# A change to a kernel

A Trainium2 kernel in raw Bass. Each change is traced through the code before it is run; then its result is given, and at the end why.

## The inputs

From the reference program:

~~~python
kernel_name = 'mk_xattn_ffn_d1_seqx_r8_43a415'
~~~

The reference program's inputs, by name, type and shape:

~~~text
x: float32 [128, 64, 128]
ctx_1024: float32 [128, 64, 128]
L0_xattn_Wq: float32 [128, 128]
L0_xattn_bq: float32 [128]
L0_xattn_Wk: float32 [128, 128]
L0_xattn_bk: float32 [128]
L0_xattn_Wv: float32 [128, 128]
L0_xattn_bv: float32 [128]
L0_xattn_Wo: float32 [128, 128]
L0_xattn_bo: float32 [128]
L0_ffn_Wr: float32 [8, 128]
L0_ffn_br: float32 [8]
L0_ffn_W1: float32 [8, 512, 128]
L0_ffn_b1: float32 [8, 512]
L0_ffn_W2: float32 [8, 128, 512]
L0_ffn_b2: float32 [8, 128]
~~~

## The kernel

This version passes the check below. Parts that the changes do not touch are left out, as marked.

~~~python
import concourse.bass as bass
from concourse import mybir
from contextlib import ExitStack
import numpy as np
P = 128
D = 128
SEQ = 64
BATCH = 128
TOK = BATCH * SEQ
NT = TOK // P
GT = 4
NG = NT // GT
GW = GT * P
H = 16
DK = D // H
HP = H // 2
E = 8
F = 512
FC = F // P
CAP = TOK + P
NB = TOK // P + E
PADS = NB - TOK // P
ROWS = E * CAP + PADS * P
KR = 4
RW = 2 * D + 4
ID = 2 * D
EPS = 1e-5
SCALE = float(1.0 / np.sqrt(np.float32(DK)))
C_ID, C_TRI, C_ONE, C_OB, C_JM, C_PREF, C_BASE, C_LIM, C_BLK, C_EPS, C_END = np.cumsum(
# ... lines 30 to 53 left out
        self.it, self.r, self.ring = it, r, ring
        self.n = it * ring + r
    def back(self, k):
        q, r = divmod(self.r - k, self.ring)
        return Step(self.it + q if q else self.it, r, self.ring)
def need(eng, sem, value):
    if not isinstance(value, int) or value > 0:
        eng.wait_ge(sem, value)
def steps(eng, first, last, ring, body, peel=0, tail=0):
    lo = -(-max(first, peel) // ring)
    hi = (last - tail) // ring
    for n in range(first, lo * ring):
        body(Step(n // ring, n % ring, ring))
    if hi - lo > 1:
        with eng.Fori(lo, hi) as it:
            for r in range(ring):
                body(Step(it, r, ring))
    else:
        hi = lo
    for n in range(hi * ring, last):
        body(Step(n // ring, n % ring, ring))
def build(nc, x, ctxT, wq, wk, wv, wo, bq, bk, bv, bo, wr, br, w1, b1, w2, b2, con, pad, ids, out):
    f32, i32 = mybir.dt.float32, mybir.dt.int32
    ALU, ACT, AX = mybir.AluOpType, mybir.ActivationFunctionType, mybir.AxisListType
    x_v = x.rearrange("(t p) d -> p t d", p=P)
    rows = nc.dram_tensor("rows", (ROWS, RW), f32).ap()
    ctx = ExitStack()
    with ctx:
        def sb(name, *shape, dt=f32):
            return ctx.enter_context(nc.sbuf_tensor(name, list(shape), dt))
        def sem(name):
            return ctx.enter_context(nc.semaphore(name))
        def sems(name, n):
            return [sem(f"{name}{i}") for i in range(n)]
        X = sb("X", P, NT, D)
        BIG = sb("BIG", P, 3 * TOK)
        QT = BIG[:, 0:TOK]
        KT = BIG[:, TOK:2 * TOK]
        V = BIG[:, 2 * TOK:3 * TOK]
        C = sb("C", P, C_END)
        ident, tri, ones = C[:, C_ID:C_ID + P], C[:, C_TRI:C_TRI + P], C[:, C_ONE:C_ONE + P]
        WQ, WK, WV, WO = (sb(n, P, D) for n in ("WQ", "WK", "WV", "WO"))
        BV, BO = sb("BV", P, D), sb("BO", P, D)
        BQK = sb("BQK", P, 2)
        WR, BR = sb("WR", P, E), sb("BR", P, E)
        STAT = sb("STAT", P, GT, 6)
        MS = sb("MS", P, 4, GT)
        MV = sb("MV", P, 2, 2, GT)
        SD = sb("SD", P, 2, GT)
        RSTD = sb("RSTD", P, GT)
        QS = sb("QS", P, KR, P)
        KJ = sb("KJ", P, KR, 2, 4, SEQ)
        KM = sb("KM", P, KR, 2, H, SEQ)
        SB = sb("SB", P, 2, H * SEQ)
        MX = sb("MX", P, 2, H)
        PT = sb("PT", P, 2, HP, P)
        XN = SB[:].rearrange("p r (t d) -> p (r t) d", d=D)[:, 0:2 * GT, :].rearrange("p (r t) d -> p r t d", r=2)
        XNT = SB[:, 1, :].rearrange("p (r w) -> p r w", r=2)
        CT = PT[:, 0].rearrange("p (r a) d -> p r (a d)", r=2)
        VP = sb("VP", P, 2, 2, HP, 32)
        RD = sb("RD", P, P)
        OT = sb("OT", P, 2, P)
        def big(at, *shape):
            n = int(np.prod(shape))
            v = BIG[:, at:at + n]
            if len(shape) == 2:
                v = v.rearrange("p (a b) -> p a b", a=shape[0])
            if len(shape) == 3:
                v = v.rearrange("p (a b c) -> p a b c", a=shape[0], b=shape[1])
            return v, at + n
        at = 0
        RG, at = big(at, 2, GT, RW)
        X1T, at = big(at, 2, GW)
        LG, at = big(at, GT, E)
        TOP, at = big(at, GT)
        HOT, at = big(at, 2, GT, E)
        PREF, at = big(at, GT, E)
        BASE, at = big(at, GT + 1, E)
        POS, at = big(at, GT, E)
        DEST, at = big(at, GT)
        PADR, at = big(at, RW)
        CMP, at = big(at, NB * E)
        TE, at = big(at, 6, E)
        TB, at = big(at, 4, NB)
        W2, at = big(at, E, FC, D)
        B1, at = big(at, E, FC)
        B2, at = big(at, E, D)
        W1, at = big(at, 4, F)
        RT, at = big(at, 4, RW)
        XT, at = big(at, 2, P)
        HT, at = big(at, 2, F)
        YO, at = big(at, 4, D)
        assert at <= 3 * TOK
        IDS = sb("IDS", P, NT, dt=i32)
        DESTI = sb("DESTI", P, 2, GT, dt=i32)
        TABI = sb("TABI", 1, 2, NB, dt=i32)
        CNTI = sb("CNTI", 1, E, dt=i32)
        PS = ctx.enter_context(nc.psum_tensor("PS", [P, 8 * 512], f32))
        def bank(k, n=1):
            return PS[:, 512 * k:512 * (k + n)]
        con_in, con2_in, w2_in = sem("con_in"), sem("con2_in"), sem("w2_in")
        x_in, ct_in = sems("x_in", 2), sems("ct_in", 2)
        stat_done, mv_done, sd_done, rstd_done, xn_done = (sem(n) for n in ("stat_done", "mv_done", "sd_done", "rstd_done", "xn_done"))
# ... lines 157 to 161 left out
        qs_in, km_in = sems("qs_in", KR), sems("km_in", KR)
        kj_done, vp_done = sem("kj_done"), sem("vp_done")
        s_done, mx_done, sub_done, exp_done = (sem(n) for n in ("s_done", "mx_done", "sub_done", "exp_done"))
        pt_done, pt_ready, od_done, rd_done, ot_ready = (sem(n) for n in ("pt_done", "pt_ready", "od_done", "rd_done", "ot_ready"))
        wo_done, x1_done = sem("wo_done"), sem("x1_done")
        half_done, gap_done, half2, gap2 = (sem(n) for n in ("half_done", "gap_done", "half2", "gap2"))
        stat2, mv2, sd2, rstd2, xn2 = (sem(n) for n in ("stat2", "mv2", "sd2", "rstd2", "xn2"))
        x1c_done, id_done, xt2_done, x1t_ready = (sem(n) for n in ("x1c_done", "id_done", "xt2_done", "x1t_ready"))
        lg_done, lg_ready, top_done, eq_done, pref_done, best_done, hot_done = (
            sem(n) for n in ("lg_done", "lg_ready", "top_done", "eq_done", "pref_done", "best_done", "hot_done"))
        rank_done, base_step, pos_done, posm_done, dest_done, desti_done = (
            sem(n) for n in ("rank_done", "base_step", "pos_done", "posm_done", "dest_done", "desti_done"))
        base_carry = sem("base_carry")
        routed, sent = sems("routed", 2), sem("sent")
        padr_in, pads_out, pad_out = sem("padr_in"), sem("pads_out"), sem("pad_out")
        cnt_ready, tab_step, tab_ready = sem("cnt_ready"), sem("tab_step"), sem("tab_ready")
        rt_in, w1_in, y_out = sems("rt_in", 4), sems("w1_in", 4), sems("y_out", 4)
        bx_done, bxt_ready, h_done, hb_done, h_ready = (sem(n) for n in ("bx_done", "bxt_ready", "h_done", "hb_done", "h_ready"))
# ... lines 180 to 182 left out
        def _(sp):
            for dst, src in ((C[:], con), (WQ[:], wq), (WK[:], wk), (WV[:], wv), (BQK[:, 0:1], bq),
                             (BQK[:, 1:2], bk), (WO[:], wo), (BV[:], bv), (BO[:], bo), (WR[:], wr),
                             (BR[:], br), (IDS[:], ids)):
                sp.dma_start(dst, src).then_inc(con_in, 16)
            def load_group(s):
                def go(before):
                    if before:
                        sp.wait_ge(stat_done, s.n - 1)
                    sp.dma_start(X[:, bass.ds(s.n * GT, GT), :], x_v[:, bass.ds(s.n * GT, GT), :]).then_inc(x_in[s.r], 16)
                    if before:
                        sp.wait_ge(v_done, s.n - 1)
                        sp.wait_ge(k_done, s.n - 1)
                    sp.dma_start(CT[:, s.r, :], ctxT[:, bass.ds(s.n * GW, GW)]).then_inc(ct_in[s.r], 16)
                go(not isinstance(s.n, int) or s.n >= 2)
            steps(sp, 0, NG, 2, load_group, peel=2)
            sp.wait_ge(q_kept, NG)
            sp.wait_ge(zeroed, 2)
            def spread(s):
                need(sp, s_done, s.n - KR + 1)
                sp.dma_start(QS[:, s.r, :], QT[:, bass.ds(s.n * P, P)]).then_inc(qs_in[s.r], 16)
                sp.wait_ge(kj_done, s.n + 1)
                for g in range(4):
                    r = slice(32 * g, 32 * g + 32)
                    sp.dma_start(KM[r, s.r, :, 4 * g:4 * g + 4, :], KJ[r, s.r]).then_inc(km_in[s.r], 16)
            steps(sp, 0, NT, KR, spread, peel=4)
            sp.wait_ge(vp_done, NT)
            for r in range(KR):
                sp.wait_ge(qs_in[r], 16 * (NT // KR))
            sp.dma_start(PADR[:], pad).then_inc(padr_in, 16)
            sp.dma_start(W2[:], w2).then_inc(w2_in, 16)
            sp.dma_start(B1[:], b1).then_inc(w2_in, 16)
            sp.dma_start(B2[:], b2).then_inc(w2_in, 16)
            sp.wait_ge(padr_in, 16)
            for k in range(PADS):
                sp.dma_start(rows[E * CAP + k * P:E * CAP + (k + 1) * P, :], PADR[:]).then_inc(pads_out, 16)
            sp.wait_ge(cnt_ready, 1)
            for e in range(E):
                end = sp.value_load(CNTI[0:1, e:e + 1], min_val=0, max_val=ROWS - P)
                sp.dma_start(rows[bass.ds(end, P), :], PADR[:]).then_inc(pads_out, 16)
            sp.wait_ge(tab_ready, 1)
            sp.wait_ge(pads_out, 16 * (PADS + E))
            for r in range(2):
                sp.wait_ge(routed[r], 16 * GT * (NG // 2))
            def load_block(s):
                row = sp.value_load(TABI[0:1, 0, bass.ds(s.n, 1)], min_val=0, max_val=ROWS - P)
                ex = sp.value_load(TABI[0:1, 1, bass.ds(s.n, 1)], min_val=0, max_val=E - 1)
                need(sp, h_done, s.n - 3)
                sp.dma_start(W1[:, s.r, :], w1[:, bass.ds(ex * F, F)]).then_inc(w1_in[s.r], 16)
                need(sp, y_out[s.r], 16 * s.it)
                sp.dma_start(RT[:, s.r, :], rows[bass.ds(row, P), :]).then_inc(rt_in[s.r], 16)
            steps(sp, 0, NB, 4, load_block, peel=4)
        @block.gpsimd
        def _(pool):
# ... lines 237 to 267 left out
            def route(s):
                need(pool, routed[s.r], 16 * GT * s.it)
                nc.gpsimd.tensor_copy(RG[:, s.r, :, ID:ID + 1].bitcast(i32), IDS[:, bass.ds(s.n * GT, GT)].unsqueeze(2)).then_inc(id_done, 1)
                pool.wait_ge(id_done, s.n + 1)
                pool.wait_ge(desti_done, s.n + 1)
                pool.wait_ge(x1c_done, s.n + 1)
                pool.sem_inc(sent, 1)
                for t in range(GT):
                    nc.gpsimd.indirect_dma_start(
                        out=rows, out_offset=bass.IndirectOffsetOnAxis(ap=DESTI[:, s.r, t:t + 1], axis=0),
                        in_=RG[:, s.r, t, :], in_offset=None, bounds_check=last_row, oob_is_err=False).then_inc(routed[s.r], 16)
            pool.wait_ge(x1_done, NT)
            for r in range(KR):
                pool.wait_ge(qs_in[r], 16 * (NT // KR))
            steps(pool, 0, NG, 2, route, peel=2)
            def home(s):
                pool.wait_ge(yo_ready, s.n + 1)
                pool.sem_inc(sent, 1)
                nc.gpsimd.indirect_dma_start(
                    out=out, out_offset=bass.IndirectOffsetOnAxis(ap=RT[:, s.r, ID:ID + 1].bitcast(i32), axis=0),
                    in_=YO[:, s.r, :], in_offset=None, bounds_check=last_token, oob_is_err=False).then_inc(y_out[s.r], 16)
            steps(pool, 0, NB, 4, home)
            for r in range(4):
                pool.wait_ge(y_out[r], 16 * (NB // 4))
        @block.scalar
        def _(act):
            act.wait_ge(con_in, 16 * 12)
            def root(s, mv, sd, rstd):
                need(act, rstd, s.n - 1)
                act.wait_ge(mv, s.n + 1)
                nc.scalar.activation(SD[:, s.r, :], MV[:, s.r, 1, :], ACT.Sqrt, bias=C[:, C_EPS:C_EPS + 1]).then_inc(sd, 1)
            def keep(t):
                whole = not isinstance(t.n, int)
                if whole or t.n < NG:
                    root(t, mv_done, sd_done, rstd_done)
# ... lines 303 to 327 left out
            for r in range(KR):
                act.wait_ge(qs_in[r], 16 * (NT // KR))
            def stage3(t):
                whole = not isinstance(t.n, int)
                if whole or t.n < NG:
                    root(t, mv2, sd2, rstd2)
                if not whole and t.n < 1:
                    return
                s = t.back(1)
                need(act, routed[s.r], 16 * GT * s.it)
                nc.scalar.copy(RG[:, s.r, :, D:2 * D], X[:, bass.ds(s.n * GT, GT), :]).then_inc(x1c_done, 1)
                act.wait_ge(xt2_done, s.n + 1)
                need(act, lg_done, s.n - 1)
                nc.scalar.copy(X1T[:, s.r, :], bank(s.r)).then_inc(x1t_ready, 1)
            steps(act, 0, NG + 1, 2, stage3, peel=4, tail=1)
            def ffn(s):
                if not (isinstance(s.n, int) and s.n >= NB):
                    act.wait_ge(bx_done, s.n + 1)
# ... lines 346 to 349 left out
                b = s.back(1)
                act.wait_ge(hb_done, b.n + 1)
                nc.scalar.activation(HT[:, b.r % 2, :], HT[:, b.r % 2, :], ACT.Relu).then_inc(h_ready, 1)
            act.wait_ge(lg_done, NG)
            steps(act, 0, NB + 1, 4, ffn, peel=4, tail=1)
        @block.vector
        def _(dve):
            dve.wait_ge(con_in, 16 * 12)
            dve.wait_ge(bo_mm, 1)
            nc.vector.tensor_tensor(BO[:], bank(0)[:, 0:D], BO[:], ALU.add).then_inc(bo_ready, 1)
            def moments(src, s, stat, half, gap, mv, done):
                n = s.n
                need(dve, half, n)
                need(dve, mv, n)
                for t in range(GT):
                    last = nc.vector.bn_stats(STAT[:, t, :], src(t))
                last.then_inc(stat, 1)
                dve.wait_ge(stat, n + 1)
                m0, m1, v0, v1 = (STAT[:, :, k] for k in (1, 4, 2, 5))
                nc.vector.tensor_tensor(MS[:, 0, :], m0, m1, ALU.add)
                nc.vector.tensor_tensor(MS[:, 1, :], v0, v1, ALU.add)
                nc.vector.tensor_tensor(MS[:, 2, :], m0, m1, ALU.subtract).then_inc(half, 1)
                dve.wait_ge(half, n + 1)
                need(dve, done, n - 1)
                nc.vector.tensor_scalar(MV[:, s.r, 0, :], MS[:, 0, :], 0.5, None, ALU.mult)
                nc.vector.scalar_tensor_tensor(MS[:, 3, :], MS[:, 2, :], 0.25, MS[:, 2, :], ALU.mult, ALU.mult).then_inc(gap, 1)
                dve.wait_ge(gap, n + 1)
                nc.vector.scalar_tensor_tensor(MV[:, s.r, 1, :], MS[:, 1, :], 1.0 / D, MS[:, 3, :], ALU.mult, ALU.add).then_inc(mv, 1)
            def normalise(src, dst, s, sd, rstd, done):
                n = s.n
                need(dve, done, n)
                dve.wait_ge(sd, n + 1)
                nc.vector.reciprocal(RSTD[:], SD[:, s.r, :]).then_inc(rstd, 1)
                dve.wait_ge(rstd, n + 1)
                for t in range(GT):
                    last = nc.vector.tensor_scalar(dst(t), src(t), MV[:, s.r, 0, t:t + 1], RSTD[:, t:t + 1], ALU.subtract, ALU.mult)
                last.then_inc(done, 1)
            def stage1(s):
                whole = not isinstance(s.n, int)
                if whole or s.n < NG:
                    dve.wait_ge(x_in[s.r], 16 * (s.it + 1))
                    xg = X[:, bass.ds(s.n * GT, GT), :]
                    moments(lambda t: xg[:, t, :], s, stat_done, half_done, gap_done, mv_done, xn_done)
                if whole or 1 <= s.n < NG + 1:
# ... lines 394 to 396 left out
                    normalise(lambda t: xb[:, t, :], lambda t: XN[:, b.r, t, :], b, sd_done, rstd_done, xn_done)
# ... lines 398 to 431 left out
            dve.wait_ge(vp_done, NT)
            dve.wait_ge(x1_done, NT)
            nc.vector.tensor_copy(BASE[:, 0, :], C[:, C_BASE:C_BASE + E]).then_inc(base_carry, 1)
            def stage3(s):
                whole = not isinstance(s.n, int)
                if whole or s.n < NG:
                    xg = X[:, bass.ds(s.n * GT, GT), :]
                    moments(lambda t: xg[:, t, :], s, stat2, half2, gap2, mv2, xn2)
                if whole or 1 <= s.n < NG + 1:
                    b = s.back(1)
                    need(dve, routed[b.r], 16 * GT * b.it)
                    xb = X[:, bass.ds(b.n * GT, GT), :]
                    normalise(lambda t: xb[:, t, :], lambda t: RG[:, b.r, t, 0:D], b, sd2, rstd2, xn2)
                if not whole and s.n < 2:
                    return
                b = s.back(2)
                bank_b = bank(2 + b.r)
                need(dve, dest_done, b.n)
                need(dve, desti_done, b.n)
                dve.wait_ge(lg_done, b.n + 1)
                nc.vector.tensor_tensor(LG[:], bank_b[:, 0:GT * E].rearrange("p (t e) -> p t e", e=E),
                                        BR[:].unsqueeze(1).to_broadcast([P, GT, E]), ALU.add).then_inc(lg_ready, 1)
                dve.wait_ge(lg_ready, b.n + 1)
                nc.vector.tensor_reduce(TOP[:], LG[:], axis=AX.X, op=ALU.max).then_inc(top_done, 1)
                dve.wait_ge(top_done, b.n + 1)
                nc.vector.tensor_tensor(PREF[:], LG[:], TOP[:].unsqueeze(2).to_broadcast([P, GT, E]), ALU.is_ge).then_inc(eq_done, 1)
                dve.wait_ge(eq_done, b.n + 1)
                nc.vector.tensor_tensor(LG[:], PREF[:], C[:, C_PREF:C_PREF + E].unsqueeze(1).to_broadcast([P, GT, E]), ALU.mult).then_inc(pref_done, 1)
                dve.wait_ge(pref_done, b.n + 1)
                nc.vector.tensor_reduce(TOP[:], LG[:], axis=AX.X, op=ALU.max).then_inc(best_done, 1)
                dve.wait_ge(best_done, b.n + 1)
                need(dve, rank_done, b.n - 1)
                nc.vector.tensor_tensor(HOT[:, b.r], LG[:], TOP[:].unsqueeze(2).to_broadcast([P, GT, E]), ALU.is_ge).then_inc(hot_done, 1)
                dve.wait_ge(hot_done, b.n + 1)
                dve.wait_ge(rank_done, b.n + 1)
                dve.wait_ge(base_carry, b.n + 1)
                bk = bank(4 + b.r)
                for t in range(GT):
                    nc.vector.tensor_tensor(BASE[:, t + 1, :], BASE[:, t, :], bk[:, 32 + t * E:32 + t * E + E], ALU.add).then_inc(base_step, 1)
                    dve.wait_ge(base_step, b.n * GT + t + 1)
                nc.vector.tensor_tensor(POS[:], bk[:, 0:32].rearrange("p (t e) -> p t e", e=E), BASE[:, 0:GT, :], ALU.add).then_inc(pos_done, 1)
                dve.wait_ge(pos_done, b.n + 1)
                nc.vector.tensor_copy(BASE[:, 0, :], BASE[:, GT, :]).then_inc(base_carry, 1)
                nc.vector.tensor_tensor(LG[:], POS[:], HOT[:, b.r], ALU.mult).then_inc(posm_done, 1)
                dve.wait_ge(posm_done, b.n + 1)
                nc.vector.tensor_reduce(DEST[:], LG[:], axis=AX.X, op=ALU.add).then_inc(dest_done, 1)
                dve.wait_ge(dest_done, b.n + 1)
                need(dve, routed[b.r], 16 * GT * b.it)
                nc.vector.tensor_copy(DESTI[:, b.r, :], DEST[:]).then_inc(desti_done, 1)
            steps(dve, 0, NG + 2, 2, stage3, peel=4, tail=2)
            dve.wait_ge(base_carry, NG + 1)
            nc.vector.tensor_copy(CNTI[:], BASE[0:1, 0, :]).then_inc(cnt_ready, 1)
            made = [0]
            def link(ins):
                made[0] += 1
                ins.then_inc(tab_step, 1)
                dve.wait_ge(tab_step, made[0])
            def row(k):
                return TE[0:1, k, :]
            link(nc.vector.tensor_tensor(row(0), BASE[0:1, 0, :], C[0:1, C_BASE:C_BASE + E], ALU.subtract))
# ... lines 492 to 514 left out
            def ffn(s):
# ... lines 516 to 524 left out
                if whole or s.n >= 1:
# ... lines 526 to 531 left out
                    dve.wait_ge(yx_done, b.n + 1)
                    nc.vector.tensor_tensor(YO[:, b.r, :], YO[:, b.r, :], RT[:, b.r, D:2 * D], ALU.add).then_inc(yo_ready, 1)
            steps(dve, 0, NB + 1, 4, ffn, peel=4, tail=1)
        @block.tensor
        def _(pe):
# ... lines 537 to 603 left out
            pe.wait_ge(sub_done, NT)
            pe.wait_ge(x1_done, NT)
            pe.wait_ge(pt_ready, NT)
            def stage3(s):
                whole = not isinstance(s.n, int)
                if whole or s.n < NG:
                    pe.wait_ge(xn2, s.n + 1)
                    need(pe, x1t_ready, s.n - 1)
                    for t in range(GT):
                        last = nc.tensor.transpose(bank(s.r)[:, t * P:(t + 1) * P], RG[:, s.r, t, 0:D], ident)
                    last.then_inc(xt2_done, 1)
                if whole or s.n >= 1:
                    b = s.back(1)
                    pe.wait_ge(hot_done, b.n + 1)
                    need(pe, pos_done, b.n - 1)
                    hot = HOT[:, b.r].rearrange("p t e -> p (t e)")
                    nc.tensor.matmul(bank(4 + b.r)[:, 0:32], tri, hot, start=True, stop=True)
                    nc.tensor.matmul(bank(4 + b.r)[:, 32:64], ones, hot, start=True, stop=True).then_inc(rank_done, 1)
                if whole or s.n < NG:
                    pe.wait_ge(x1t_ready, s.n + 1)
                    need(pe, lg_ready, s.n - 1)
                    for t in range(GT):
                        last = nc.tensor.matmul(bank(2 + s.r)[:, t * E:(t + 1) * E], X1T[:, s.r, t * P:(t + 1) * P], WR[:], start=True, stop=True)
                    last.then_inc(lg_done, 1)
            steps(pe, 0, NG + 1, 2, stage3, peel=4, tail=1)
            pe.wait_ge(w2_in, 48)
            pe.wait_ge(tab_ready, 1)
            def transpose_rows(s):
                whole = not isinstance(s.n, int)
                pe.wait_ge(rt_in[s.r], 16 * (s.it + 1))
                need(pe, bxt_ready, s.n - 1)
                nc.tensor.transpose(bank(s.r % 2)[:, 0:P], RT[:, s.r, 0:D], ident).then_inc(bx_done, 1)
            def ffn(s):
# ... lines 637 to 639 left out
                if whole or 1 <= s.n < NB + 1:
                    b = s.back(1)
                    pe.wait_ge(bxt_ready, b.n + 1)
                    pe.wait_ge(w1_in[b.r], 16 * (b.it + 1))
                    need(pe, hb_done, b.n - 1)
                    for c in range(FC):
                        last = nc.tensor.matmul(bank(2 + b.r % 2)[:, c * P:(c + 1) * P], W1[:, b.r, c * P:(c + 1) * P],
                                                XT[:, b.r % 2, :], start=True, stop=True)
                    last.then_inc(h_done, 1)
                if whole or s.n >= 2:
                    b = s.back(2)
# ... lines 651 to 653 left out
                    for c in range(FC):
                        w = W2[:, bass.ds(ex, 1), c, :].rearrange("p a d -> p (a d)")
                        last = nc.tensor.matmul(bank(4 + b.r % 2)[:, 0:D], HT[:, b.r % 2, c * P:(c + 1) * P], w,
                                                start=c == 0, stop=c == FC - 1)
                    last.then_inc(y_done, 1)
            steps(pe, 0, NB + 2, 4, ffn, peel=4, tail=2)
def kernel(x, ctx_1024, L0_xattn_Wq, L0_xattn_bq, L0_xattn_Wk, L0_xattn_bk, L0_xattn_Wv, L0_xattn_bv,
# ... lines 661 to 663 left out
    def lay(a):
        return np.ascontiguousarray(a)
# ... lines 666 to 683 left out
    args = [nc.dram_tensor("in_" + k, a.shape, mybir.dt.from_np(a.dtype), kind="ExternalInput").ap()
            for k, a in arrays.items()]
    out = nc.dram_tensor("out", (TOK, D), mybir.dt.float32, kind="ExternalOutput").ap()
# ... lines 687 to 690 left out
~~~

## The check

Each version is built for the chip and then run in the instruction-level simulator with its race detector on. The run must end, and the outputs must be finite and agree with the reference within bounds. A version can fail by a data race, a semaphore race, a deadlock, NaN or inf, wrong values, a read of memory that it has not written, or a refusal by the build. The simulator fills memory that was never written with NaN and refuses most reads of bytes that still belong to an earlier tile. The race detector takes semaphore waits and drains, with what follows from them, as order. Queue order serves between TensorE's matmuls and transposes, except in the row-tile case below; on another engine it does not order a compute instruction's write after an earlier compute instruction's read, whatever the distance. It also counts as data races, when nothing orders them, two engines on one PSUM bank and 32-partition quadrant, reads included; two matmuls from different row tiles of one tiling mode into one bank and quadrant; and two Pool instructions in which different Q7 cores both read or both write the same 16 partitions, the cores being counted from each operand's start partition. A wait on an engine's compute instruction covers its earlier compute instructions. Most reads of SBUF or PSUM bytes last written under another tensor's name are refused, padding included.

## Change 1, to the kernel above

~~~diff
--- before.py
+++ after.py
@@ -22,6 +22,9 @@
 PADS = NB - TOK // P
 ROWS = E * CAP + PADS * P
 KR = 4
+ST = 4 * GT
+NS = NT // ST
+RR = 8
 RW = 2 * D + 4
 ID = 2 * D
 EPS = 1e-5
@@ -122,30 +125,36 @@
                 v = v.rearrange("p (a b c) -> p a b c", a=shape[0], b=shape[1])
             return v, at + n
         at = 0
-        RG, at = big(at, 2, GT, RW)
-        X1T, at = big(at, 2, GW)
-        LG, at = big(at, GT, E)
-        TOP, at = big(at, GT)
-        HOT, at = big(at, 2, GT, E)
-        PREF, at = big(at, GT, E)
-        BASE, at = big(at, GT + 1, E)
-        POS, at = big(at, GT, E)
-        DEST, at = big(at, GT)
+        RG, at = big(at, NT, RW)
+        X1T, at = big(at, ST * P)
+        STAT2, at = big(at, ST, 6)
+        MS2, at = big(at, 4, ST)
+        MV2, at = big(at, 1, 2, ST)
+        SD2, at = big(at, 1, ST)
+        RSTD2, at = big(at, ST)
+        LG, at = big(at, ST, E)
+        TOP, at = big(at, ST)
+        HOT, at = big(at, ST + 1, E)
+        PREF, at = big(at, ST, E)
+        BASE, at = big(at, E)
+        POS, at = big(at, ST + 1, E)
+        DEST, at = big(at, ST)
         PADR, at = big(at, RW)
         CMP, at = big(at, NB * E)
         TE, at = big(at, 6, E)
         TB, at = big(at, 4, NB)
-        W2, at = big(at, E, FC, D)
         B1, at = big(at, E, FC)
         B2, at = big(at, E, D)
-        W1, at = big(at, 4, F)
-        RT, at = big(at, 4, RW)
+        RT, at = big(at, RR, RW)
         XT, at = big(at, 2, P)
-        HT, at = big(at, 2, F)
-        YO, at = big(at, 4, D)
+        km = KM[:].rearrange("p r b h k -> p (r b h k)")
+        W2 = km[:, E * F:2 * E * F].rearrange("p (e c d) -> p e c d", e=E, c=FC)
+        HT = SB[:, 0, :].rearrange("p (r f) -> p r f", r=2)
+        YO = SB[:, 1, :].rearrange("p (r d) -> p r d", r=RR)
+        W1S = PT[:].rearrange("p r a b -> p (r a b)").rearrange("p (r f) -> p r f", r=4)
         assert at <= 3 * TOK
         IDS = sb("IDS", P, NT, dt=i32)
-        DESTI = sb("DESTI", P, 2, GT, dt=i32)
+        DESTI = sb("DESTI", P, NS, ST, dt=i32)
         TABI = sb("TABI", 1, 2, NB, dt=i32)
         CNTI = sb("CNTI", 1, E, dt=i32)
         PS = ctx.enter_context(nc.psum_tensor("PS", [P, 8 * 512], f32))
@@ -169,13 +178,14 @@
         x1c_done, id_done, xt2_done, x1t_ready = (sem(n) for n in ("x1c_done", "id_done", "xt2_done", "x1t_ready"))
         lg_done, lg_ready, top_done, eq_done, pref_done, best_done, hot_done = (
             sem(n) for n in ("lg_done", "lg_ready", "top_done", "eq_done", "pref_done", "best_done", "hot_done"))
-        rank_done, base_step, pos_done, posm_done, dest_done, desti_done = (
+        rank_done, base_first, pos_done, posm_done, dest_done, desti_done = (
             sem(n) for n in ("rank_done", "base_step", "pos_done", "posm_done", "dest_done", "desti_done"))
         base_carry = sem("base_carry")
-        routed, sent = sems("routed", 2), sem("sent")
+        routed, sent = sem("routed"), sem("sent")
         padr_in, pads_out, pad_out = sem("padr_in"), sem("pads_out"), sem("pad_out")
         cnt_ready, tab_step, tab_ready = sem("cnt_ready"), sem("tab_step"), sem("tab_ready")
-        rt_in, w1_in, y_out = sems("rt_in", 4), sems("w1_in", 4), sems("y_out", 4)
+        rt_in, w1_in, y_out = sems("rt_in", RR), sems("w1_in", 4), sems("y_out", RR)
+        w1_all = sem("w1_all")
         bx_done, bxt_ready, h_done, hb_done, h_ready = (sem(n) for n in ("bx_done", "bxt_ready", "h_done", "hb_done", "h_ready"))
         y_done, yx_done, yo_ready = sem("y_done"), sem("yx_done"), sem("yo_ready")
         block = ctx.enter_context(nc.Block())
@@ -206,32 +216,38 @@
                     r = slice(32 * g, 32 * g + 32)
                     sp.dma_start(KM[r, s.r, :, 4 * g:4 * g + 4, :], KJ[r, s.r]).then_inc(km_in[s.r], 16)
             steps(sp, 0, NT, KR, spread, peel=4)
+            sp.wait_ge(s_done, NT)
+            sp.dma_start(km[:, 0:E * F], w1).then_inc(w1_all, 16)
+            sp.dma_start(W2, w2).then_inc(w2_in, 16)
             sp.wait_ge(vp_done, NT)
             for r in range(KR):
                 sp.wait_ge(qs_in[r], 16 * (NT // KR))
             sp.dma_start(PADR[:], pad).then_inc(padr_in, 16)
-            sp.dma_start(W2[:], w2).then_inc(w2_in, 16)
             sp.dma_start(B1[:], b1).then_inc(w2_in, 16)
             sp.dma_start(B2[:], b2).then_inc(w2_in, 16)
             sp.wait_ge(padr_in, 16)
             for k in range(PADS):
                 sp.dma_start(rows[E * CAP + k * P:E * CAP + (k + 1) * P, :], PADR[:]).then_inc(pads_out, 16)
             sp.wait_ge(cnt_ready, 1)
-            for e in range(E):
+            for e in range(E // 2):
                 end = sp.value_load(CNTI[0:1, e:e + 1], min_val=0, max_val=ROWS - P)
                 sp.dma_start(rows[bass.ds(end, P), :], PADR[:]).then_inc(pads_out, 16)
             sp.wait_ge(tab_ready, 1)
+            sp.wait_ge(w1_all, 16)
             sp.wait_ge(pads_out, 16 * (PADS + E))
-            for r in range(2):
-                sp.wait_ge(routed[r], 16 * GT * (NG // 2))
+            sp.wait_ge(routed, 16 * NT)
             def load_block(s):
-                row = sp.value_load(TABI[0:1, 0, bass.ds(s.n, 1)], min_val=0, max_val=ROWS - P)
-                ex = sp.value_load(TABI[0:1, 1, bass.ds(s.n, 1)], min_val=0, max_val=E - 1)
-                need(sp, h_done, s.n - 3)
-                sp.dma_start(W1[:, s.r, :], w1[:, bass.ds(ex * F, F)]).then_inc(w1_in[s.r], 16)
-                need(sp, y_out[s.r], 16 * s.it)
-                sp.dma_start(RT[:, s.r, :], rows[bass.ds(row, P), :]).then_inc(rt_in[s.r], 16)
-            steps(sp, 0, NB, 4, load_block, peel=4)
+                whole = not isinstance(s.n, int)
+                if whole or s.n < NB:
+                    row = sp.value_load(TABI[0:1, 0, bass.ds(s.n, 1)], min_val=0, max_val=ROWS - P)
+                    need(sp, y_out[s.r], 16 * s.it)
+                    sp.dma_start(RT[:, s.r, :], rows[bass.ds(row, P), :]).then_inc(rt_in[s.r], 16)
+                if whole or s.n >= 3:
+                    b = s.back(3)
+                    ex = sp.value_load(TABI[0:1, 1, bass.ds(b.n, 1)], min_val=0, max_val=E - 1)
+                    need(sp, h_done, b.n - 3)
+                    sp.dma_start(W1S[:, b.r % 4, :], km[:, bass.ds(ex * F, F)]).then_inc(w1_in[b.r % 4], 16)
+            steps(sp, 0, NB + 3, RR, load_block, peel=RR, tail=3)
         @block.gpsimd
         def _(pool):
             nc.gpsimd.memset(KM[:], 0.0).then_inc(zeroed, 1)
@@ -265,41 +281,44 @@
                     last.then_inc(vp_done, 1)
             steps(pool, 0, NT + 3, KR, masks, peel=8, tail=3)
             last_row, last_token = pool.to_reg(ROWS - 1), pool.to_reg(TOK - 1)
+            pool.wait_ge(x1_done, NT)
+            for r in range(KR):
+                pool.wait_ge(qs_in[r], 16 * (NT // KR))
+            nc.gpsimd.tensor_copy(RG[:, :, ID:ID + 1].bitcast(i32), IDS[:].unsqueeze(2)).then_inc(id_done, 1)
+            pool.wait_ge(id_done, 1)
             def route(s):
-                need(pool, routed[s.r], 16 * GT * s.it)
-                nc.gpsimd.tensor_copy(RG[:, s.r, :, ID:ID + 1].bitcast(i32), IDS[:, bass.ds(s.n * GT, GT)].unsqueeze(2)).then_inc(id_done, 1)
-                pool.wait_ge(id_done, s.n + 1)
+                pool.wait_ge(dest_done, s.n + 1)
+                nc.gpsimd.tensor_copy(DESTI[:, s.r, :], DEST[:]).then_inc(desti_done, 1)
                 pool.wait_ge(desti_done, s.n + 1)
                 pool.wait_ge(x1c_done, s.n + 1)
                 pool.sem_inc(sent, 1)
-                for t in range(GT):
+                for t in range(ST):
+                    at = s.n * ST + t
                     nc.gpsimd.indirect_dma_start(
                         out=rows, out_offset=bass.IndirectOffsetOnAxis(ap=DESTI[:, s.r, t:t + 1], axis=0),
-                        in_=RG[:, s.r, t, :], in_offset=None, bounds_check=last_row, oob_is_err=False).then_inc(routed[s.r], 16)
-            pool.wait_ge(x1_done, NT)
-            for r in range(KR):
-                pool.wait_ge(qs_in[r], 16 * (NT // KR))
-            steps(pool, 0, NG, 2, route, peel=2)
+                        in_=RG[:, bass.ds(at, 1), :].rearrange("p a w -> p (a w)"), in_offset=None,
+                        bounds_check=last_row, oob_is_err=False).then_inc(routed, 16)
+            steps(pool, 0, NS, NS, route)
             def home(s):
                 pool.wait_ge(yo_ready, s.n + 1)
                 pool.sem_inc(sent, 1)
                 nc.gpsimd.indirect_dma_start(
                     out=out, out_offset=bass.IndirectOffsetOnAxis(ap=RT[:, s.r, ID:ID + 1].bitcast(i32), axis=0),
                     in_=YO[:, s.r, :], in_offset=None, bounds_check=last_token, oob_is_err=False).then_inc(y_out[s.r], 16)
-            steps(pool, 0, NB, 4, home)
-            for r in range(4):
-                pool.wait_ge(y_out[r], 16 * (NB // 4))
+            steps(pool, 0, NB, RR, home)
+            for r in range(RR):
+                pool.wait_ge(y_out[r], 16 * (NB // RR))
         @block.scalar
         def _(act):
             act.wait_ge(con_in, 16 * 12)
-            def root(s, mv, sd, rstd):
-                need(act, rstd, s.n - 1)
+            def root(s, dst, src, mv, sd, rstd):
+                need(act, rstd, s.n + 1 - s.ring)
                 act.wait_ge(mv, s.n + 1)
-                nc.scalar.activation(SD[:, s.r, :], MV[:, s.r, 1, :], ACT.Sqrt, bias=C[:, C_EPS:C_EPS + 1]).then_inc(sd, 1)
+                nc.scalar.activation(dst[:, s.r, :], src[:, s.r, 1, :], ACT.Sqrt, bias=C[:, C_EPS:C_EPS + 1]).then_inc(sd, 1)
             def keep(t):
                 whole = not isinstance(t.n, int)
                 if whole or t.n < NG:
-                    root(t, mv_done, sd_done, rstd_done)
+                    root(t, SD, MV, mv_done, sd_done, rstd_done)
                 if not whole and t.n < 1:
                     return
                 s = t.back(1)
@@ -327,19 +346,14 @@
             act.wait_ge(x1_done, NT)
             for r in range(KR):
                 act.wait_ge(qs_in[r], 16 * (NT // KR))
-            def stage3(t):
-                whole = not isinstance(t.n, int)
-                if whole or t.n < NG:
-                    root(t, mv2, sd2, rstd2)
-                if not whole and t.n < 1:
-                    return
-                s = t.back(1)
-                need(act, routed[s.r], 16 * GT * s.it)
-                nc.scalar.copy(RG[:, s.r, :, D:2 * D], X[:, bass.ds(s.n * GT, GT), :]).then_inc(x1c_done, 1)
-                act.wait_ge(xt2_done, s.n + 1)
-                need(act, lg_done, s.n - 1)
-                nc.scalar.copy(X1T[:, s.r, :], bank(s.r)).then_inc(x1t_ready, 1)
-            steps(act, 0, NG + 1, 2, stage3, peel=4, tail=1)
+            def stage3(s):
+                root(s, SD2, MV2, mv2, sd2, rstd2)
+                nc.scalar.copy(RG[:, bass.ds(s.n * ST, ST), D:2 * D], X[:, bass.ds(s.n * ST, ST), :]).then_inc(x1c_done, 1)
+                need(act, lg_done, s.n)
+                for j in range(4):
+                    act.wait_ge(xt2_done, s.n * 4 + j + 1)
+                    nc.scalar.copy(X1T[:, j * GW:(j + 1) * GW], bank(j)).then_inc(x1t_ready, 1)
+            steps(act, 0, NS, 1, stage3, peel=1)
             def ffn(s):
                 if not (isinstance(s.n, int) and s.n >= NB):
                     act.wait_ge(bx_done, s.n + 1)
@@ -350,51 +364,58 @@
                 b = s.back(1)
                 act.wait_ge(hb_done, b.n + 1)
                 nc.scalar.activation(HT[:, b.r % 2, :], HT[:, b.r % 2, :], ACT.Relu).then_inc(h_ready, 1)
-            act.wait_ge(lg_done, NG)
+            act.wait_ge(padr_in, 16)
+            act.wait_ge(cnt_ready, 1)
+            for e in range(E // 2, E):
+                end = act.value_load(CNTI[0:1, e:e + 1], min_val=0, max_val=ROWS - P)
+                act.dma_start(rows[bass.ds(end, P), :], PADR[:]).then_inc(pads_out, 16)
+            act.wait_ge(lg_done, NS)
             steps(act, 0, NB + 1, 4, ffn, peel=4, tail=1)
         @block.vector
         def _(dve):
             dve.wait_ge(con_in, 16 * 12)
             dve.wait_ge(bo_mm, 1)
             nc.vector.tensor_tensor(BO[:], bank(0)[:, 0:D], BO[:], ALU.add).then_inc(bo_ready, 1)
-            def moments(src, s, stat, half, gap, mv, done):
+            def moments(src, s, tiles, bufs, stat, half, gap, mv, done):
                 n = s.n
+                st, ms, mvs, _ = bufs
                 need(dve, half, n)
                 need(dve, mv, n)
-                for t in range(GT):
-                    last = nc.vector.bn_stats(STAT[:, t, :], src(t))
+                for t in range(tiles):
+                    last = nc.vector.bn_stats(st[:, t, :], src(t))
                 last.then_inc(stat, 1)
                 dve.wait_ge(stat, n + 1)
-                m0, m1, v0, v1 = (STAT[:, :, k] for k in (1, 4, 2, 5))
-                nc.vector.tensor_tensor(MS[:, 0, :], m0, m1, ALU.add)
-                nc.vector.tensor_tensor(MS[:, 1, :], v0, v1, ALU.add)
-                nc.vector.tensor_tensor(MS[:, 2, :], m0, m1, ALU.subtract).then_inc(half, 1)
+                m0, m1, v0, v1 = (st[:, :, k] for k in (1, 4, 2, 5))
+                nc.vector.tensor_tensor(ms[:, 0, :], m0, m1, ALU.add)
+                nc.vector.tensor_tensor(ms[:, 1, :], v0, v1, ALU.add)
+                nc.vector.tensor_tensor(ms[:, 2, :], m0, m1, ALU.subtract).then_inc(half, 1)
                 dve.wait_ge(half, n + 1)
-                need(dve, done, n - 1)
-                nc.vector.tensor_scalar(MV[:, s.r, 0, :], MS[:, 0, :], 0.5, None, ALU.mult)
-                nc.vector.scalar_tensor_tensor(MS[:, 3, :], MS[:, 2, :], 0.25, MS[:, 2, :], ALU.mult, ALU.mult).then_inc(gap, 1)
+                need(dve, done, n + 1 - s.ring)
+                nc.vector.tensor_scalar(mvs[:, s.r, 0, :], ms[:, 0, :], 0.5, None, ALU.mult)
+                nc.vector.scalar_tensor_tensor(ms[:, 3, :], ms[:, 2, :], 0.25, ms[:, 2, :], ALU.mult, ALU.mult).then_inc(gap, 1)
                 dve.wait_ge(gap, n + 1)
-                nc.vector.scalar_tensor_tensor(MV[:, s.r, 1, :], MS[:, 1, :], 1.0 / D, MS[:, 3, :], ALU.mult, ALU.add).then_inc(mv, 1)
-            def normalise(src, dst, s, sd, rstd, done):
+                nc.vector.scalar_tensor_tensor(mvs[:, s.r, 1, :], ms[:, 1, :], 1.0 / D, ms[:, 3, :], ALU.mult, ALU.add).then_inc(mv, 1)
+            def normalise(src, dst, s, tiles, bufs, root, sd, rstd, done):
                 n = s.n
+                _, _, mvs, inv = bufs
                 need(dve, done, n)
                 dve.wait_ge(sd, n + 1)
-                nc.vector.reciprocal(RSTD[:], SD[:, s.r, :]).then_inc(rstd, 1)
+                nc.vector.reciprocal(inv[:], root[:, s.r, :]).then_inc(rstd, 1)
                 dve.wait_ge(rstd, n + 1)
-                for t in range(GT):
-                    last = nc.vector.tensor_scalar(dst(t), src(t), MV[:, s.r, 0, t:t + 1], RSTD[:, t:t + 1], ALU.subtract, ALU.mult)
+                for t in range(tiles):
+                    last = nc.vector.tensor_scalar(dst(t), src(t), mvs[:, s.r, 0, t:t + 1], inv[:, t:t + 1], ALU.subtract, ALU.mult)
                 last.then_inc(done, 1)
             def stage1(s):
                 whole = not isinstance(s.n, int)
                 if whole or s.n < NG:
                     dve.wait_ge(x_in[s.r], 16 * (s.it + 1))
                     xg = X[:, bass.ds(s.n * GT, GT), :]
-                    moments(lambda t: xg[:, t, :], s, stat_done, half_done, gap_done, mv_done, xn_done)
+                    moments(lambda t: xg[:, t, :], s, GT, (STAT, MS, MV, RSTD), stat_done, half_done, gap_done, mv_done, xn_done)
                 if whole or 1 <= s.n < NG + 1:
                     b = s.back(1)
                     need(dve, xt_done, b.n - 1)
                     xb = X[:, bass.ds(b.n * GT, GT), :]
-                    normalise(lambda t: xb[:, t, :], lambda t: XN[:, b.r, t, :], b, sd_done, rstd_done, xn_done)
+                    normalise(lambda t: xb[:, t, :], lambda t: XN[:, b.r, t, :], b, GT, (STAT, MS, MV, RSTD), SD, sd_done, rstd_done, xn_done)
                 if not whole and s.n < 2:
                     return
                 b = s.back(2)
@@ -431,56 +452,50 @@
                 dve.wait_ge(qs_in[r], 16 * (NT // KR))
             dve.wait_ge(vp_done, NT)
             dve.wait_ge(x1_done, NT)
-            nc.vector.tensor_copy(BASE[:, 0, :], C[:, C_BASE:C_BASE + E]).then_inc(base_carry, 1)
+            nc.vector.memset(HOT[:, ST, :], 0.0).then_inc(base_first, 1)
+            nc.vector.tensor_copy(BASE[:], C[:, C_BASE:C_BASE + E]).then_inc(base_carry, 1)
             def stage3(s):
                 whole = not isinstance(s.n, int)
-                if whole or s.n < NG:
-                    xg = X[:, bass.ds(s.n * GT, GT), :]
-                    moments(lambda t: xg[:, t, :], s, stat2, half2, gap2, mv2, xn2)
-                if whole or 1 <= s.n < NG + 1:
-                    b = s.back(1)
-                    need(dve, routed[b.r], 16 * GT * b.it)
-                    xb = X[:, bass.ds(b.n * GT, GT), :]
-                    normalise(lambda t: xb[:, t, :], lambda t: RG[:, b.r, t, 0:D], b, sd2, rstd2, xn2)
-                if not whole and s.n < 2:
-                    return
-                b = s.back(2)
-                bank_b = bank(2 + b.r)
-                need(dve, dest_done, b.n)
-                need(dve, desti_done, b.n)
-                dve.wait_ge(lg_done, b.n + 1)
-                nc.vector.tensor_tensor(LG[:], bank_b[:, 0:GT * E].rearrange("p (t e) -> p t e", e=E),
-                                        BR[:].unsqueeze(1).to_broadcast([P, GT, E]), ALU.add).then_inc(lg_ready, 1)
-                dve.wait_ge(lg_ready, b.n + 1)
-                nc.vector.tensor_reduce(TOP[:], LG[:], axis=AX.X, op=ALU.max).then_inc(top_done, 1)
-                dve.wait_ge(top_done, b.n + 1)
-                nc.vector.tensor_tensor(PREF[:], LG[:], TOP[:].unsqueeze(2).to_broadcast([P, GT, E]), ALU.is_ge).then_inc(eq_done, 1)
-                dve.wait_ge(eq_done, b.n + 1)
-                nc.vector.tensor_tensor(LG[:], PREF[:], C[:, C_PREF:C_PREF + E].unsqueeze(1).to_broadcast([P, GT, E]), ALU.mult).then_inc(pref_done, 1)
-                dve.wait_ge(pref_done, b.n + 1)
-                nc.vector.tensor_reduce(TOP[:], LG[:], axis=AX.X, op=ALU.max).then_inc(best_done, 1)
-                dve.wait_ge(best_done, b.n + 1)
-                need(dve, rank_done, b.n - 1)
-                nc.vector.tensor_tensor(HOT[:, b.r], LG[:], TOP[:].unsqueeze(2).to_broadcast([P, GT, E]), ALU.is_ge).then_inc(hot_done, 1)
-                dve.wait_ge(hot_done, b.n + 1)
-                dve.wait_ge(rank_done, b.n + 1)
-                dve.wait_ge(base_carry, b.n + 1)
-                bk = bank(4 + b.r)
-                for t in range(GT):
-                    nc.vector.tensor_tensor(BASE[:, t + 1, :], BASE[:, t, :], bk[:, 32 + t * E:32 + t * E + E], ALU.add).then_inc(base_step, 1)
-                    dve.wait_ge(base_step, b.n * GT + t + 1)
-                nc.vector.tensor_tensor(POS[:], bk[:, 0:32].rearrange("p (t e) -> p t e", e=E), BASE[:, 0:GT, :], ALU.add).then_inc(pos_done, 1)
-                dve.wait_ge(pos_done, b.n + 1)
-                nc.vector.tensor_copy(BASE[:, 0, :], BASE[:, GT, :]).then_inc(base_carry, 1)
-                nc.vector.tensor_tensor(LG[:], POS[:], HOT[:, b.r], ALU.mult).then_inc(posm_done, 1)
-                dve.wait_ge(posm_done, b.n + 1)
-                nc.vector.tensor_reduce(DEST[:], LG[:], axis=AX.X, op=ALU.add).then_inc(dest_done, 1)
-                dve.wait_ge(dest_done, b.n + 1)
-                need(dve, routed[b.r], 16 * GT * b.it)
-                nc.vector.tensor_copy(DESTI[:, b.r, :], DEST[:]).then_inc(desti_done, 1)
-            steps(dve, 0, NG + 2, 2, stage3, peel=4, tail=2)
-            dve.wait_ge(base_carry, NG + 1)
-            nc.vector.tensor_copy(CNTI[:], BASE[0:1, 0, :]).then_inc(cnt_ready, 1)
+                bufs = (STAT2, MS2, MV2, RSTD2)
+                if whole or s.n < NS:
+                    xg = X[:, bass.ds(s.n * ST, ST), :]
+                    moments(lambda t: xg[:, t, :], s, ST, bufs, stat2, half2, gap2, mv2, xn2)
+                b = s.back(1)
+                if whole or s.n >= 1:
+                    need(dve, dest_done, b.n)
+                    need(dve, desti_done, b.n)
+                    dve.wait_ge(lg_done, b.n + 1)
+                    nc.vector.tensor_tensor(LG[:], bank(5)[:, 0:ST * E].rearrange("p (t e) -> p t e", e=E),
+                                            BR[:].unsqueeze(1).to_broadcast([P, ST, E]), ALU.add).then_inc(lg_ready, 1)
+                    dve.wait_ge(lg_ready, b.n + 1)
+                    nc.vector.tensor_reduce(TOP[:], LG[:], axis=AX.X, op=ALU.max).then_inc(top_done, 1)
+                    dve.wait_ge(top_done, b.n + 1)
+                    nc.vector.tensor_tensor(PREF[:], LG[:], TOP[:].unsqueeze(2).to_broadcast([P, ST, E]), ALU.is_ge).then_inc(eq_done, 1)
+                    dve.wait_ge(eq_done, b.n + 1)
+                    nc.vector.tensor_tensor(LG[:], PREF[:], C[:, C_PREF:C_PREF + E].unsqueeze(1).to_broadcast([P, ST, E]), ALU.mult).then_inc(pref_done, 1)
+                    dve.wait_ge(pref_done, b.n + 1)
+                    nc.vector.tensor_reduce(TOP[:], LG[:], axis=AX.X, op=ALU.max).then_inc(best_done, 1)
+                    dve.wait_ge(best_done, b.n + 1)
+                    need(dve, rank_done, b.n)
+                    nc.vector.tensor_tensor(HOT[:, 0:ST, :], LG[:], TOP[:].unsqueeze(2).to_broadcast([P, ST, E]), ALU.is_ge).then_inc(hot_done, 1)
+                if whole or s.n < NS:
+                    xg = X[:, bass.ds(s.n * ST, ST), :]
+                    rg = RG[:, bass.ds(s.n * ST, ST), :]
+                    normalise(lambda t: xg[:, t, :], lambda t: rg[:, t, 0:D], s, ST, bufs, SD2, sd2, rstd2, xn2)
+                if whole or s.n >= 1:
+                    dve.wait_ge(rank_done, b.n + 1)
+                    dve.wait_ge(base_carry, b.n + 1)
+                    dve.wait_ge(hot_done, b.n + 1)
+                    nc.vector.tensor_tensor(POS[:], bank(4)[:, 0:(ST + 1) * E].rearrange("p (t e) -> p t e", e=E),
+                                            BASE[:].unsqueeze(1).to_broadcast([P, ST + 1, E]), ALU.add).then_inc(pos_done, 1)
+                    dve.wait_ge(pos_done, b.n + 1)
+                    nc.vector.tensor_copy(BASE[:], POS[:, ST, :]).then_inc(base_carry, 1)
+                    nc.vector.tensor_tensor(LG[:], POS[:, 0:ST, :], HOT[:, 0:ST, :], ALU.mult).then_inc(posm_done, 1)
+                    dve.wait_ge(posm_done, b.n + 1)
+                    nc.vector.tensor_reduce(DEST[:], LG[:], axis=AX.X, op=ALU.add).then_inc(dest_done, 1)
+            steps(dve, 0, NS + 1, 1, stage3, peel=1, tail=1)
+            dve.wait_ge(base_carry, NS + 1)
+            nc.vector.tensor_copy(CNTI[:], BASE[0:1, :]).then_inc(cnt_ready, 1)
             made = [0]
             def link(ins):
                 made[0] += 1
@@ -488,7 +503,7 @@
                 dve.wait_ge(tab_step, made[0])
             def row(k):
                 return TE[0:1, k, :]
-            link(nc.vector.tensor_tensor(row(0), BASE[0:1, 0, :], C[0:1, C_BASE:C_BASE + E], ALU.subtract))
+            link(nc.vector.tensor_tensor(row(0), BASE[0:1, :], C[0:1, C_BASE:C_BASE + E], ALU.subtract))
             cm = CMP[0:1, 0:E * NT].rearrange("p (e m) -> p e m", e=E)
             link(nc.vector.tensor_tensor(cm, row(0).unsqueeze(2).to_broadcast([1, E, NT]),
                                          C[0:1, C_LIM:C_LIM + NT].unsqueeze(1).to_broadcast([1, E, NT]), ALU.is_gt))
@@ -531,7 +546,7 @@
                                             B2[:, bass.ds(exb, 1), :].rearrange("p a c -> p (a c)"), ALU.add).then_inc(yx_done, 1)
                     dve.wait_ge(yx_done, b.n + 1)
                     nc.vector.tensor_tensor(YO[:, b.r, :], YO[:, b.r, :], RT[:, b.r, D:2 * D], ALU.add).then_inc(yo_ready, 1)
-            steps(dve, 0, NB + 1, 4, ffn, peel=4, tail=1)
+            steps(dve, 0, NB + 1, RR, ffn, peel=RR, tail=1)
         @block.tensor
         def _(pe):
             pe.wait_ge(con_in, 16 * 12)
@@ -604,28 +619,33 @@
             pe.wait_ge(sub_done, NT)
             pe.wait_ge(x1_done, NT)
             pe.wait_ge(pt_ready, NT)
+            pe.wait_ge(base_first, 1)
             def stage3(s):
                 whole = not isinstance(s.n, int)
-                if whole or s.n < NG:
-                    pe.wait_ge(xn2, s.n + 1)
-                    need(pe, x1t_ready, s.n - 1)
-                    for t in range(GT):
-                        last = nc.tensor.transpose(bank(s.r)[:, t * P:(t + 1) * P], RG[:, s.r, t, 0:D], ident)
-                    last.then_inc(xt2_done, 1)
                 if whole or s.n >= 1:
                     b = s.back(1)
                     pe.wait_ge(hot_done, b.n + 1)
-                    need(pe, pos_done, b.n - 1)
-                    hot = HOT[:, b.r].rearrange("p t e -> p (t e)")
-                    nc.tensor.matmul(bank(4 + b.r)[:, 0:32], tri, hot, start=True, stop=True)
-                    nc.tensor.matmul(bank(4 + b.r)[:, 32:64], ones, hot, start=True, stop=True).then_inc(rank_done, 1)
-                if whole or s.n < NG:
-                    pe.wait_ge(x1t_ready, s.n + 1)
-                    need(pe, lg_ready, s.n - 1)
-                    for t in range(GT):
-                        last = nc.tensor.matmul(bank(2 + s.r)[:, t * E:(t + 1) * E], X1T[:, s.r, t * P:(t + 1) * P], WR[:], start=True, stop=True)
+                    need(pe, pos_done, b.n)
+                    sums = bank(4)[:, 0:(ST + 1) * E]
+                    nc.tensor.matmul(sums, tri, HOT[:].rearrange("p t e -> p (t e)"), start=True, stop=False)
+                    for t in range(ST):
+                        last = nc.tensor.matmul(sums[:, (t + 1) * E:].rearrange("p (t e) -> p t e", e=E), ones,
+                                                HOT[:, t:t + 1, :].to_broadcast([P, ST - t, E]), start=False, stop=t == ST - 1)
+                    last.then_inc(rank_done, 1)
+                if whole or s.n < NS:
+                    pe.wait_ge(xn2, s.n + 1)
+                    for j in range(4):
+                        need(pe, x1t_ready, s.n * 4 - 3 + j)
+                        for t in range(GT):
+                            last = nc.tensor.transpose(bank(j)[:, t * P:(t + 1) * P], RG[:, s.n * ST + j * GT + t, 0:D], ident)
+                        last.then_inc(xt2_done, 1)
+                    need(pe, lg_ready, s.n)
+                    for t in range(ST):
+                        if t % GT == 0:
+                            pe.wait_ge(x1t_ready, s.n * 4 + t // GT + 1)
+                        last = nc.tensor.matmul(bank(5)[:, t * E:(t + 1) * E], X1T[:, t * P:(t + 1) * P], WR[:], start=True, stop=True)
                     last.then_inc(lg_done, 1)
-            steps(pe, 0, NG + 1, 2, stage3, peel=4, tail=1)
+            steps(pe, 0, NS + 1, NS, stage3)
             pe.wait_ge(w2_in, 48)
             pe.wait_ge(tab_ready, 1)
             def transpose_rows(s):
@@ -640,10 +660,10 @@
                 if whole or 1 <= s.n < NB + 1:
                     b = s.back(1)
                     pe.wait_ge(bxt_ready, b.n + 1)
-                    pe.wait_ge(w1_in[b.r], 16 * (b.it + 1))
+                    pe.wait_ge(w1_in[b.r % 4], 16 * (2 * b.it + b.r // 4 + 1))
                     need(pe, hb_done, b.n - 1)
                     for c in range(FC):
-                        last = nc.tensor.matmul(bank(2 + b.r % 2)[:, c * P:(c + 1) * P], W1[:, b.r, c * P:(c + 1) * P],
+                        last = nc.tensor.matmul(bank(2 + b.r % 2)[:, c * P:(c + 1) * P], W1S[:, b.r % 4, c * P:(c + 1) * P],
                                                 XT[:, b.r % 2, :], start=True, stop=True)
                     last.then_inc(h_done, 1)
                 if whole or s.n >= 2:
@@ -656,7 +676,7 @@
                         last = nc.tensor.matmul(bank(4 + b.r % 2)[:, 0:D], HT[:, b.r % 2, c * P:(c + 1) * P], w,
                                                 start=c == 0, stop=c == FC - 1)
                     last.then_inc(y_done, 1)
-            steps(pe, 0, NB + 2, 4, ffn, peel=4, tail=2)
+            steps(pe, 0, NB + 2, RR, ffn, peel=RR, tail=2)
 def kernel(x, ctx_1024, L0_xattn_Wq, L0_xattn_bq, L0_xattn_Wk, L0_xattn_bk, L0_xattn_Wv, L0_xattn_bv,
            L0_xattn_Wo, L0_xattn_bo, L0_ffn_Wr, L0_ffn_br, L0_ffn_W1, L0_ffn_b1, L0_ffn_W2, L0_ffn_b2):
     import concourse.bacc as bacc
~~~

### Trace

1. Hunks in order.
   - Constants: ST=16, NS=4, RR=8.
   - Buffers: RG holds all 64 tiles. New STAT2, MS2, MV2, SD2, RSTD2. HOT and POS get 17 rows, BASE one. W1 and W2 move into KM, HT and YO into SB, W1S into PT. RT becomes 8 deep, DESTI 4x16.
   - Semaphores: one `routed`; 8 each of `rt_in` and `y_out`; `w1_all`; `base_first`.
   - SP: early weight loads, half of the end pads, W1S copies lagging by 3.
   - Pool: one id copy, the DEST cast, route by supertile.
   - ACT: `root` with buffers, new stage3, the other half of the pads.
   - DVE: moments and normalise parametrised, stage3 reordered.
   - PE: prefix sums accumulated in bank 4, logits in bank 5, transposes in banks 0-3, FFN ring 8.

2. Space. RG 64·260=16640; X1T 2048 gives 18688; the statistics add 96+64+32+16+16 for 18912; LG to DEST add 128+16+136+128+8+136+16 for 19480; PADR, CMP, TE and TB reach 20652; B1 and B2 21708; RT 2080 gives 23788; XT 24044. The limit is 24576, so the assert holds. KM is 4·2·16·64=8192 words, exactly w1 and w2 at 4096 each. SB halves of 1024 hold HT 2·512 and YO 8·128; PT of 2048 holds 4·512. DESTI grows by 224 bytes.

3. RG now covers QT, KT and part of V, where the old layout ended before V. Can a live V or KT be overwritten? Pool, ACT and DVE wait `x1_done` NT and all `qs_in`. x1 follows the output product, which needs VP, so the V reads are done; the scores need KM, filled by SP after `kj_done`, so the KJ reads are done. DVE also waits `vp_done`. SP writes PADR, B1 and B2 only in V, after `vp_done` NT. The producer bodies are partly left out, but these printed waits hold the chain.

4. RG columns 257-259 are never written by the new code, yet the scatter reads full rows of 260. Those bytes were QT, KT or V under the same name BIG, fully filled, so they are neither foreign nor NaN.

5. KM reuse: `sp.wait_ge(s_done, NT)` precedes both loads. The QS ring wait `s.n - KR + 1` shows one increment per tile, so the last score read is done. SB and PT: DVE writes HT and YO after `x1_done` NT; SP writes W1S after `tab_ready`, which DVE gives after that same wait. PE's `w2_in` 48 still counts three DMAs.

6. DVE stage3 loop: n=0 peeled, loop 1..3, n=4 last. n=0: moments, then normalise waiting `sd2`≥1. n=1: moments wait `half2`≥1, `mv2`≥1, `xn2`≥1, all earlier; the router for b=0 waits `lg_done`≥1; HOT; normalise 1 waits `sd2`≥2; then `rank_done`≥1. n=4 does only b=3. ACT trip 1 root needs `mv2`≥2 and `rstd2`≥1, both given before normalise 1. PE step 1 waits `hot_done`≥1, ranks, then `xn2`≥2. No cycle appears.

7. WAR on single buffers. MV2 is rewritten after `xn2`≥n, which followed `sd2`≥n, so ACT's read is over. SD2 waits `rstd2`≥n. LG waits `dest_done`; DEST waits `desti_done`≥b.n, Pool's previous cast. HOT waits `rank_done`≥b.n, and DVE's own read ended at `posm_done`. POS waits `base_carry`≥b.n+1, whose copy read row 16; its other reader ended at `posm_done`. BASE is rewritten after `pos_done`. TOP is guarded by `eq_done` and `hot_done`.

8. PE loop: `steps(pe, 0, 5, 4)` has hi-lo=1, so it unrolls n=0..4. Transpose into bank j at n=1 waits `x1t_ready`≥1+j, the count after ACT copied bank j at n=0. Logits wait 4n+t//4+1, at n=3 up to 16. X1T: ACT waits `lg_done`≥n before overwriting. Bank 5 waits `lg_ready`≥n, bank 4 `pos_done`≥b.n. No engine pair shares a bank unordered.

9. Are the sums right? tri with start=True covers all 136 columns; each later matmul t adds the ones product to tiles t+1..16, start=False, in the same bank and quadrants with the bits set by the first. The Trainium skill (PSUM page) says such a matmul adds where the bit is set. Tile 16 of HOT is zero by `memset`, awaited through `base_first`, so POS row 16 is the running total, as before. The output at t=15 is [P,1,8], matching its operand. stop=True is set only on the matmul that writes the last columns; the same page says last_mm has no observable effect on hardware. Counts to 8192 are exact.

10. Pool route unrolls with r=n, so DESTI slots never repeat. The cast waits `dest_done`, the scatter `desti_done`, `x1c_done` and the earlier `id_done`; DVE's normalise of tile n precedes `dest_done` n+1. `routed` is awaited only at its full 64·16=1024, so partial counts cannot mislead. Many scatters may be in flight; the skill's carveout warning concerns descriptor overflow, but gives no count that this exceeds.

11. Pads: SP does e=0..3, ACT 4..7 after `padr_in` and `cnt_ready`. 8+8 DMAs make 256, the full total SP awaits. Destinations start at each expert's end, beyond the routed rows, CAP leaving P rows spare.

12. FFN. SP: n=0..7 peeled, loop 1..8, then 72..74, where only the lagged part runs. RT n waits `y_out` of n-8. W1S b waits `h_done`≥b-3, so block b-4 has finished with the slot and with its semaphore. PE waits 16·(2·it+r//4+1)=16·(n//4+1): n=5 gives 32, n=71 gives 288. For PE at block n-1, SP must reach step n+2, needing `y_out` of n-6, already produced by older PE steps: no deadlock. Pool's final waits are 16·9. DVE ring 8 matches RT and YO; its `ffn` is partly left out. ACT keeps ring 4 and uses parity only, consistent with 8.

13. Weighing: no fault is traced. The riskiest new access is the subset accumulation in bank 4, closed by the start=True matmul over all 136 columns with `rank_done` on the last one; next is W1S reuse, closed by `need(sp, h_done, b.n - 3)`. Left-out bodies and the scatter depth leave some doubt. The forecast is a pass.

Verdict before the run: it passes the check (chance of passing: 82 in 100).

### Result

The version passed the check.

## Why change 1 passed

A near version failed with a semaphore race:

~~~text
SemaphoreRace: Pool (I-1226) waits for semaphore $172 routed >= 256, which can be met by Pool (I-1188) (incremented it to 16), Pool (I-1189) (incremented it to 32), Pool (I-1190) (incremented it to 48), Pool (I-1191) (incremented it to 64), Pool (I-1192) (incremented it to 80), Pool (I-1193) (incremented it to 96), Pool (I-1194) (incremented it to 112), Pool (I-1195) (incremented it to 128), Pool (I-1196) (incremented it to 144), Pool (I-1197) (incremented it to 160), Pool (I-1198) (incremented it to 176), Pool (I-1199) (incremented it to 192), Pool (I-1200) (incremented it to 208), Pool (I-1201) (incremented it to 224), Pool (I-1202) (incremented it to 240), Pool (I-1203) (incremented it to [cut]
~~~

From that version to this one:

~~~diff
--- before.py
+++ after.py
@@ -155,5 +155,5 @@
         assert at <= 3 * TOK
         IDS = sb("IDS", P, NT, dt=i32)
-        DESTI = sb("DESTI", P, 2, ST, dt=i32)
+        DESTI = sb("DESTI", P, NS, ST, dt=i32)
         TABI = sb("TABI", 1, 2, NB, dt=i32)
         CNTI = sb("CNTI", 1, E, dt=i32)
@@ -288,5 +288,4 @@
             pool.wait_ge(id_done, 1)
             def route(s):
-                need(pool, routed, 16 * ST * (s.n - 1))
                 pool.wait_ge(dest_done, s.n + 1)
                 nc.gpsimd.tensor_copy(DESTI[:, s.r, :], DEST[:]).then_inc(desti_done, 1)
@@ -300,5 +299,5 @@
                         in_=RG[:, bass.ds(at, 1), :].rearrange("p a w -> p (a w)"), in_offset=None,
                         bounds_check=last_row, oob_is_err=False).then_inc(routed, 16)
-            steps(pool, 0, NS, 2, route, peel=2)
+            steps(pool, 0, NS, NS, route)
             def home(s):
                 pool.wait_ge(yo_ready, s.n + 1)
~~~

The easiest place to break was the single `routed` semaphore. Up to 64 scatters raise it by 16 each, and scatters from two supertiles can be in flight together, so a partial count such as 256 does not say which ones landed. The near version kept two DESTI slots and guarded their reuse with `need(pool, routed, 16 * ST * (s.n - 1))`. At s.n = 2 that is 16·16·1 = 256, the value in the message. Scatters of supertile 1 were already issued by then, so their increments could fill the count while one of supertile 0 was still reading its offsets. The message lists increments from 16 upward and is cut before it names the later ones, so the exact offending instruction is likely one of supertile 1.

Here `DESTI = sb("DESTI", P, NS, ST, dt=i32)` gives each of the four supertiles its own slot, and `steps(pool, 0, NS, NS, route)` makes s.r equal s.n, so no reuse wait is needed. The one remaining wait, `sp.wait_ge(routed, 16 * NT)`, asks for 1024, the sum of all 64 increments, which only all of them can meet. The rule comes from the message and from the Trainium skill's DMA page, which says that two DMAs in flight on one semaphore can satisfy a partial wait early.

The trace in hindsight. The forecast was right. Step 10 decided it: DESTI slots never repeat, and `routed` is awaited only at 64·16 = 1024, so partial counts cannot mislead. The near run confirms that point. Step 12 is false in "needing `y_out` of n-6, already produced by older PE steps": SP step n+2 refills the slot of block n-6, and PE step n emits the second product of block n-2, so that part holds, but `y_out` is raised by Pool's scatter in `home`, not by PE. Steps 3, 5 and 12 rested partly on left-out bodies. The result settles, for the simulator, the doubts over those bodies and the scatter depth; the chip's descriptor capacity is not run.

To carry over. When several DMA semaphores are merged into one, check every wait on it for a value below the total of all increments that may already be in flight; a slot per supertile with one full-count wait avoids such partial waits.
